# A change to a kernel

A Trainium2 kernel in Tile for eight cores. Each change is traced through the code before it is run; then its result is given, and at the end why.

## The inputs

From the reference program:

~~~python
kernel_name = 'mk_conv_preact_d2_conv_nchw512_8159a9'
_drawn_inputs = setup_float32
def setup_float32(seed: int = 0):
    np.random.seed(seed)
    _w = jnp.asarray
    def _rec_inputs():
        import jax
        import jax.numpy as jnp
        _gk = jax.random.key(0)
        x = -0.0005207 + 1.001 * jax.random.normal(jax.random.fold_in(_gk, 1), (1, 512, 64, 64), jnp.float32)
        return x
    x = _rec_inputs()
    def _L0_conv_setup():
        import jax, jax.numpy as jnp
        import numpy as np
        HEADS = 8
        def _conv1x1(x, w, gain):
            return jnp.einsum('bcxy,oc->boxy', x, w * gain)
        key = jax.random.key(0)
        ks = jax.random.split(key, 5)
        B, C, H, W = (1, 512, 64, 64)
        dim_inner = 512
        fmap = jax.random.normal(ks[0], (B, C, H, W), jnp.float32)
        wq = jax.random.normal(ks[1], (dim_inner, C), jnp.float32)
        wk = jax.random.normal(ks[2], (dim_inner, C), jnp.float32)
        wv = jax.random.normal(ks[3], (dim_inner, C), jnp.float32)
        wo = jax.random.normal(ks[4], (C, dim_inner), jnp.float32)
        return {'fmap': fmap, 'wq': wq, 'wk': wk, 'wv': wv, 'wo': wo}
    _L0_conv_all = _L0_conv_setup()
    _L0_conv_in = {k: v for k, v in _L0_conv_all.items() if k in ('wq', 'wk', 'wv', 'wo', )}
    del _L0_conv_all
    def _L1_conv_setup():
        import jax, jax.numpy as jnp
        import numpy as np
        SCOPE = 63
        IN_CHANNELS = 512
        DAMP = 0.12
        STD = 8.0
        def _mexican_hat(scope, damping, std):
            x = jnp.arange(scope, dtype=jnp.float32) - (scope - 1) / 2.0
            norm = damping * (2.0 / (jnp.sqrt(3.0 * std) * np.pi ** 0.25))
            k = norm * (1.0 - (x / std) ** 2) * jnp.exp(-x ** 2 / (2.0 * std ** 2))
            return k[None, None, :]
        def _pad_roll(k, in_channels, scope):
            pad_left = (in_channels - scope) // 2
            pad_right = in_channels - scope - pad_left
            padded = jnp.concatenate([jnp.zeros((pad_left,), k.dtype), k, jnp.zeros((pad_right,), k.dtype)])
            return jnp.roll(padded, in_channels // 2 + 1)
        key = jax.random.key(0)
        activations = jax.random.normal(key, (32, IN_CHANNELS, 56, 56), dtype=jnp.float32)
        inhibition_filter = _mexican_hat(SCOPE, DAMP, STD)
        return {'activations': activations, 'inhibition_filter': inhibition_filter}
    _L1_conv_all = _L1_conv_setup()
    _L1_conv_in = {k: v for k, v in _L1_conv_all.items() if k in ('inhibition_filter', )}
    del _L1_conv_all
    return {
        "x": x,
        "L0_conv_wq": _L0_conv_in["wq"],
        "L0_conv_wk": _L0_conv_in["wk"],
        "L0_conv_wv": _L0_conv_in["wv"],
        "L0_conv_wo": _L0_conv_in["wo"],
        "L1_conv_inhibition_filter": _L1_conv_in["inhibition_filter"],
    }
def setup_float32(seed=0):
    import zlib
    import numpy as np
    out = dict(_drawn_inputs(seed))
    spreads = {}
    factors = {}
    for name, (base, spread) in spreads.items():
        noise = np.random.default_rng([zlib.crc32(name.encode()), seed]).standard_normal(out[name].shape)
        drawn = base * np.exp(spread * noise) if base else spread * noise
        out[name] = jnp.asarray(drawn.astype(out[name].dtype))
    for name, factor in factors.items():
        out[name] = (out[name] * factor).astype(out[name].dtype)
    return out
def setup_inputs():
    return {k: jnp.asarray(v).astype(jnp.bfloat16) for k, v in setup_float32(0).items()}
~~~

## The kernel

This version passes the check below. Parts that the changes do not touch are left out, as marked.

~~~python
import numpy as np
import ml_dtypes
from concourse import mybir, bass
from concourse.kernels.custom_comms.operand import get_peer_info
from concourse.libnrt import ArmIdentity
BF = mybir.dt.bfloat16
F32 = mybir.dt.float32
ALL = [list(range(8))]
AF = mybir.ActivationFunctionType
ALU = mybir.AluOpType
AX = mybir.AxisListType
ET = mybir.EngineType
GAIN = 1.0 / float(np.sqrt(512.0))
EPS = 1e-5
NT = 8
SAFE = 200.0
CORE = ("core_a", "core_b", "hbm")
def input_shard_spec():
    return {
        "L0_conv_wq": (CORE, None),
        "L0_conv_wk": (CORE, None),
        "L0_conv_wv": (CORE, None),
    }
_PA = {}
def _logical_to_pa(l):
    if not _PA:
        for k in range(128):
            a = ArmIdentity(k, n=128)
            _PA[a.logical] = a.pa
    return _PA[l]
def _consts():
    p = np.arange(128)
    g1 = (p[:, None] // 32 == np.arange(4)[None, :]) / 32.0
# ... lines 34 to 43 left out
def kernel(tc, ins, outs):
# ... lines 45 to 47 left out
    wq, wk, wv, wo = (ins["L0_conv_" + n] for n in ("wq", "wk", "wv", "wo"))
# ... lines 49 to 52 left out
    with (
        tc.sbuf_pool(name="sb", bufs=1) as sb,
        tc.sbuf_pool(name="pp", bufs=28) as pp,
        tc.sbuf_pool(name="wk", bufs=2) as wkp,
        tc.tile_pool(name="dr", bufs=1, space=bass.MemoryType.DRAM) as dr,
# ... lines 58 to 60 left out
    ):
        ct = sb.tile([128, 276], F32, name="ct")
        G1, K8, Q32 = ct[:, 0:4], ct[0:32, 4:12], ct[0:32, 12:140]
        GM2, SEL2 = ct[:, 140:148], ct[0:8, 148:276]
        sel8 = sb.tile([8, 1024], BF, name="sel8")
        ident = sb.tile([128, 128], BF, name="ident")
        wqk_sb = sb.tile([128, 512], BF, name="wqk_sb")
        wv_sb = sb.tile([64, 512], BF, name="wv_sb")
        wo_sb = sb.tile([128, 4, 512], BF, name="wo_sb")
        woT = sb.tile([64, 8, 512], BF, name="woT")
        xs = sb.tile([128, 2048], BF, name="xs")
        xbig = sb.tile([128, NT * 2048], BF, name="xbig")
        xt = [xbig[:, t * 2048:(t + 1) * 2048].rearrange("p (k f) -> p k f", k=4) for t in range(NT)]
        big = [xbig[:, m * 4096:(m + 1) * 4096].rearrange("p (r f) -> p r f", r=8) for m in range(4)]
        xres = sb.tile([128, 4, 512], BF, name="xres")
        wT = sb.tile([128, 4, 192], BF, name="wT")
        wS = sb.tile([128, 4, 192], BF, name="wS")
        bv = sb.tile([64, 1], F32, name="bv")
        epsg = sb.tile([128, 1], F32, name="epsg")
        nbqk = sb.tile([128, 1], F32, name="nbqk")
        fr2 = sb.tile([128, 512], BF, name="fr2")
        gate = dr.tile([1, 2], F32, name="gate")
        qTa = sb.tile([128, NT * 512], BF, name="qTa")
        qT = [qTa[:, t * 512:(t + 1) * 512] for t in range(NT)]
        slowT = sb.tile([64, NT * 512], BF, name="slowT")
        um = sb.tile([128, 256], mybir.dt.uint8, name="um")
        zero = sb.tile([128, 256], BF, name="zero")
        oh8 = sb.tile([64, 8, 8], F32, name="oh8")
        mx = sb.tile([128, NT, 8], F32, name="mx")
        flag = sb.tile([1, 1], mybir.dt.int32, name="flag")
        Vr = sb.tile([128, 32, 64], BF, name="Vr")
        AAr = sb.tile([8, 512], F32, name="AAr")
        AAh = [sb.tile([8, 2, 2, 128], BF, name=f"AAh{i}") for i in range(3)]
        kTa = sb.tile([128, NT, 256], BF, name="kTa")
        kT = [kTa[:, t, :].rearrange("p (g j) -> p g j", g=2) for t in range(NT)]
        Vpa = sb.tile([128, NT * 4, 65], BF, name="Vpa")
        Vp = [Vpa[:, t * 4:(t + 1) * 4, :] for t in range(NT)]
        oTa = sb.tile([64, NT * 512], BF, name="oTa")
        oT = [oTa[:, t * 512:(t + 1) * 512] for t in range(NT)]
        rx = [sb.tile([64, 8, 64], BF, name=f"rx{t}") for t in range(NT)]
        x2 = sb.tile([128, 4, 512], F32, name="x2")
        x2b = xs[:].rearrange("p (k f) -> p k f", k=4)
        Ts = sb.tile([128, 4, 384], BF, name="Ts")
        own = wo_sb
        ones2 = sb.tile([128, 2], BF, name="ones2")
        fr = sb.tile([128, 512], BF, name="fr")
        Tt = sb.tile([128, 384], BF, name="Tt")
        scr = dr.tile([128, 512], BF, name="scr")
        gst = sb.tile([32, 2], F32, name="gst")
        gmine = sb.tile([4, 2], F32, name="gmine")
        gst2 = sb.tile([8, 8, 8], F32, name="gst2")
        gmine2 = sb.tile([8, 8], F32, name="gmine2")
        s12 = sb.tile([128, NT, 4, 2], F32, name="s12")
        s12p = sb.tile([128, 4, 2], F32, name="s12p")
        epst = sb.tile([128, 1], F32, name="epst")
        with tc.collective(replica_groups=ALL, shared_outs=[gst[:], gst2[:]] + [r[:] for r in rx] + [xbig[:]],
# ... lines 117 to 120 left out
            with tc.manual_schedule(engines={ET.PE, ET.Activation, ET.DVE, ET.SP, ET.Pool}):
# ... lines 122 to 142 left out
                def load_chunk(t, ks=range(4)):
                    for k in ks:
                        nc.sync.dma_start(out=xt[t][:, k, :].rearrange("p (c u) -> p c u", c=8), in_=xk[t, :, k])
                load_chunk(0, (0, 1, 2))
                warm = ps_s.tile([128, 2, 512], F32, name="warm", tag="S")
                def warm_pe(n, wide=512):
                    for _ in range(n):
                        nc.tensor.matmul(warm[:, 0, 0:wide], fr[:, 0:128], fr[:, 0:wide], start=True, stop=True)
                warm_pe(8)
                pw = ps_m.tile([128, 4, 128], BF, name="pw", tag="misc")
                pv = ps_m.tile([128, 4, 64], BF, name="pv", tag="misc")
# ... lines 154 to 156 left out
                st1 = wkp.tile([128, 4, 6], F32, name="st1")
                mv1 = wkp.tile([128, 2], F32, name="mv1")
# ... lines 159 to 162 left out
                pg = ps_m.tile([128, 512], F32, name="pg", tag="misc")
# ... lines 164 to 189 left out
                def var_of(ms, tag):
                    var = wkp.tile([128, 4], F32, name="var" + tag)
                    m2 = wkp.tile([128, 4], F32, name="m2" + tag)
                    nc.vector.tensor_tensor(m2[:], ms[:, :, 0], ms[:, :, 0], ALU.mult)
                    nc.vector.tensor_tensor(var[:], ms[:, :, 1], m2[:], ALU.subtract)
                    nc.vector.tensor_scalar_max(var[:], var[:], 0.0)
                    return var, m2
                gk = wkp.tile([32, 4, 2], F32, name="gk")
                nc.vector.tensor_tensor(gk[:], K8.rearrange("g (k s) -> g k s", s=2),
                                        gst[:].unsqueeze(1).broadcast_to([32, 4, 2]), ALU.mult)
                pg2 = ps_m.tile([128, 512], F32, name="pg2", tag="misc")
                nc.tensor.matmul(pg2[:, 0:8], Q32, gk[:].rearrange("g k s -> g (k s)"), start=True, stop=True)
                warm_pe(5)
                ms1 = sb.tile([128, 4, 2], F32, name="ms1")
                nc.vector.tensor_copy(ms1[:].rearrange("p k s -> p (k s)"), pg2[:, 0:8])
                var1, lv1 = var_of(ms1, "1")
                r1 = sb.tile([128, 4], F32, name="r1")
                nc.scalar.activation(lv1[:], var1[:], AF.Ln, bias=epsg[:], scale=512.0)
                nc.scalar.activation(r1[:], lv1[:], AF.Exp, scale=-0.5)
                mh = sb.tile([128, 4, 2], BF, name="mh")
                nc.vector.tensor_copy(mh[:, :, 0], ms1[:, :, 0])
                nc.vector.tensor_tensor(mh[:, :, 1], ms1[:, :, 0], mh[:, :, 0], ALU.subtract)
                pq0 = [ps_m.tile([128, 512], F32, name=f"pq0{h}", tag="misc") for h in range(2)]
                pb = ps_s.tile([128, 2, 512], F32, name="pb", tag="S")[:, 0, :]
# ... lines 214 to 219 left out
                for k in range(4):
                    nc.tensor.matmul(pb[0:64, 4:6], wS[:, k, 128:192], mh[:, k, :], start=False, stop=(k == 3),
                                     skip_group_check=True)
                nc.vector.tensor_reduce(nbqk[:], pb[:, 0:2], AX.X, ALU.add, negate=True)
                def qkv_pieces(t):
                    box = {}
                    def qk_mm():
                        if t < 2:
                            ph_ = pq0
                            if t == 1:
                                ph_ = [ps_m.tile([128, 512], F32, name=f"pq1{h}", tag="misc") for h in range(2)]
                                for h in range(2):
                                    for k in range(4):
                                        nc.tensor.matmul(ph_[h][:, 0:256], wS[:, k, 0:128],
                                                         xt[1][:, k, h * 256:(h + 1) * 256], start=(k == 0), stop=(k == 3))
                            q0 = qT[t][0:64, :].rearrange("d (h j) -> d h j", h=2)
                            q1 = qT[t][64:128, :].rearrange("d (h j) -> d h j", h=2)
                            nq, nk = nbqk[0:64, :], nbqk[64:128, :]
                            pa_, pb_ = ph_
                            nc.vector.tensor_scalar(q0[:, 0], pa_[0:64, 0:256], nq, None, ALU.add)
                            nc.scalar.activation(q0[:, 1], pb_[0:64, 0:256], AF.Identity, bias=nq)
                            nc.vector.tensor_scalar(kT[t][0:64, 0], pa_[64:128, 0:128], nk, None, ALU.add)
                            nc.scalar.activation(kT[t][0:64, 1], pb_[64:128, 0:128], AF.Identity, bias=nk)
                            nc.vector.tensor_scalar(kT[t][64:128, 0], pa_[64:128, 128:256], nk, None, ALU.add)
                            nc.scalar.activation(kT[t][64:128, 1], pb_[64:128, 128:256], AF.Identity, bias=nk)
                            nc.vector.tensor_copy(q1[:, 0], q0[:, 0])
                            nc.vector.tensor_copy(q1[:, 1], q0[:, 1])
                            if t == 0:
                                nc.vector.tensor_reduce(bv[:], pb[0:64, 4:6], AX.X, ALU.add)
                                warm_pe(5)
                        else:
                            p = ps_m.tile([128, 512], F32, name="pqk", tag="misc")
                            for k in range(4):
                                nc.tensor.matmul(p[:], wS[:, k, 0:128], xt[t][:, k, :], start=(k == 0), stop=(k == 3))
                            pk = p[64:128, :].rearrange("p (a b j) -> p a b j", b=2, j=128)
                            nc.vector.tensor_scalar(qT[t][0:64, :], p[0:64, :], nbqk[0:64, :], None, ALU.add)
                            nc.vector.tensor_scalar(kT[t][0:64], pk[:, :, 0, :], nbqk[64:128, :], None, ALU.add)
                            nc.vector.tensor_scalar(kT[t][64:128], pk[:, :, 1, :], nbqk[64:128, :], None, ALU.add)
                            nc.vector.tensor_copy(qT[t][64:128, :], qT[t][0:64, :])
                        box["qs"] = wkp.tile([64, 512], BF, name="qsq", bufs=3)
                        nc.vector.tensor_tensor(box["qs"][:], qT[t][0:64, :], qT[t][0:64, :], ALU.mult)
                        box["ks"] = wkp.tile([128, 2, 128], BF, name="ksq", bufs=3)
                        nc.gpsimd.tensor_tensor(box["ks"][:], kT[t], kT[t], ALU.mult)
                    def v_mm():
                        v = ps_m.tile([128, 512], F32, name="pvv", tag="misc")
                        for jb in range(4):
                            for k in range(4):
                                nc.tensor.matmul(v[:, jb * 64:(jb + 1) * 64], xt[t][:, k, jb * 128:(jb + 1) * 128],
                                                 wS[:, k, 128:192], start=(jb == 0 and k == 0), stop=(k == 3),
                                                 skip_group_check=True)
                        nc.vector.tensor_copy(Vr[:, 4 * t:4 * t + 4, :], v[:, 0:256].rearrange("p (j d) -> p j d", d=64))
                    def aa_mm():
                        v = ps_m.tile([128, 8], F32, name="paa8", tag="misc")
                        for jb in range(4):
                            nc.tensor.matmul(v[:, jb:jb + 1], box["qs"][:, jb * 128:(jb + 1) * 128],
                                             ones2[0:64, 0:1], start=(jb == 0), stop=True, skip_group_check=True)
                        for g in range(2):
                            nc.tensor.matmul(v[:, 4 + 2 * g:6 + 2 * g], box["ks"][:, g, :], ones2[:],
                                             start=False, stop=True, skip_group_check=True)
                        w = wkp.tile([128, 4], F32, name="wj", bufs=3)
                        nc.scalar.activation(w[:], v[:, 0:4], AF.Exp, scale=-0.125)
                        nc.vector.tensor_copy(mx[:, t, :], v[:])
                        nc.gpsimd.tensor_tensor(Vp[t][:, :, 0:64], Vr[:, 4 * t:4 * t + 4, :],
                                                w[:].unsqueeze(2).broadcast_to([128, 4, 64]), ALU.mult)
                        nc.gpsimd.tensor_copy(Vp[t][:, :, 64], w[:])
                    return [(1050, qk_mm), (550, v_mm), (220, aa_mm)]
                P = {}
                acc = {}
                def QK(b, t, g):
                    s = ps_s.tile([128, 2, 512], F32, name="S", tag="S")
                    for h in range(2):
                        r = slice(64 * h, 64 * h + 64)
                        nc.tensor.matmul(s[:, h, :], kT[t][r, g, :], qT[b][r, :], start=True, stop=True)
                    pt = pp.tile([128, 2, 512], BF, name="P", tag="P")
                    nc.scalar.activation(pt[:], s[:], AF.Exp, scale=0.25)
                    P[(b, t, g)] = pt
                def AV(b, t, g):
                    if b not in acc:
                        acc[b] = [ps_a.tile([128, 512], F32, name=f"acc{h}", tag=f"acc{h}") for h in range(2)]
                    pt = P.pop((b, t, g))
                    first = (t == 0 and g == 0)
                    last = (t == NT - 1 and g == 1)
                    for e in range(2):
                        jb = 2 * g + e
                        for i in range(4):
                            if b == NT - 1:
                                nc.tensor.matmul(acc[b][0][:, i * 65:(i + 1) * 65], pt[:, e, i * 128:(i + 1) * 128],
                                                 Vp[t][:, jb, :], start=(first and e == 0 and i == 0),
                                                 stop=(last and e == 1), skip_group_check=True)
                                continue
                            for h in range(2):
                                r = slice(64 * h, 64 * h + 64)
                                nc.tensor.matmul(acc[b][h][:, i * 65:(i + 1) * 65], pt[r, e, i * 128:(i + 1) * 128],
                                                 Vp[t][r, jb, :], start=(first and e == 0 and i == 0),
                                                 stop=(last and e == 1), skip_group_check=True)
                def finish(b):
                    a0, a1 = acc.pop(b)
                    if b == NT - 1:
                        so = a0[:, 0:260].rearrange("p (i d) -> p i d", d=65)
                    else:
                        so = wkp.tile([128, 4, 65], F32, name="so")[:]
                        sof = so.rearrange("p i d -> p (i d)")
                        nc.vector.tensor_copy(sof, a0[:, 0:260])
                        nc.vector.tensor_tensor(sof, sof, a1[:, 0:260], ALU.add)
                    rc = wkp.tile([128, 4], F32, name="rc")
                    nc.vector.reciprocal(rc[:], so[:, :, 64])
                    on = wkp.tile([128, 4, 64], BF, name="on")
                    nc.vector.tensor_tensor(on[:], so[:, :, 0:64], rc[:].unsqueeze(2).broadcast_to([128, 4, 64]), ALU.mult)
                    if b < 3:
                        nc.vector.copy_predicated(on[:].rearrange("p i d -> p (i d)"), um[:], zero[:])
                    def tr():
                        p = ps_m.tile([64, 512], BF, name="ptr", tag="misc")
                        for i in range(4):
                            nc.tensor.transpose(p[:, i * 128:(i + 1) * 128], on[:, i, :], ident[:])
                        nc.vector.scalar_tensor_tensor(oT[b], p[:], bv[:], slowT[:, b * 512:(b + 1) * 512],
                                                       ALU.subtract, ALU.add)
                        cc.remote_dma_broadcast_einops(rx[b][:], oT[b], remote_sem=s_a2a[b],
                                                       rearrange="R d (S u) -> S d R u")
                        cc.wait_inc(s_a2a[b], 16, acquire=[rx[b][:]])
                    return tr
                def proj_pieces(b):
                    box = {}
                    def part(m):
                        if m == 0:
                            box["p"] = ps_m.tile([128, 4, 64], F32, name="py", tag="misc")
                        for h in range(8):
                            nc.tensor.matmul(box["p"][:, m, :], woT[:, h, m * 128:(m + 1) * 128], rx[b][:, h, :],
                                             start=(m == 0 and h == 0), stop=(h == 7), skip_group_check=True)
                        if m == 3:
                            proj_end(b, box["p"])
                    return [lambda m=m: part(m) for m in range(4)]
                def proj_end(b, p):
                    sl = slice(b * 64, b * 64 + 64)
                    for m in range(4):
                        nc.vector.scalar_tensor_tensor(x2[:, m, sl], p[:, m, :], GAIN, xres[:, m, sl], ALU.mult, ALU.add,
                                                       accum_out=s12[:, b, m, 0:1])
                        jk = wkp.tile([128, 64], F32, name="junk", tag=f"junk{m}")
# ... lines 357 to 365 left out
                def wo_piece(m):
                    def f():
                        p = ps_m.tile([64, 8, 128], BF, name="pwo", tag="misc")
                        for h in range(8):
                            nc.tensor.transpose(p[:, h, :], wo_sb[:, m, h * 64:(h + 1) * 64], ident[:])
                        nc.vector.tensor_copy(woT[:, :, m * 128:(m + 1) * 128], p[:])
                    return (600, f, None)
                def range_flag():
                    mr = wkp.tile([128, 1], BF, name="mr")
                    nc.vector.tensor_reduce(mr[:], mx[:].rearrange("p t c -> p (t c)"), AX.X, ALU.max)
                    p = ps_m.tile([128, 512], F32, name="pfl", tag="misc")
                    nc.tensor.matmul(p[0:1, 0:128], mr[:], ident[:], start=True, stop=True)
                    m1 = wkp.tile([1, 1], F32, name="m1")
                    nc.vector.tensor_reduce(m1[:], p[0:1, 0:128], AX.X, ALU.max)
                    nc.vector.tensor_scalar(flag[:], m1[:], SAFE, None, ALU.is_le)
                def true_max_path():
                    safe = nc.values_load(flag[0:1, 0:1], engines=[ET.PE, ET.Activation, ET.DVE, ET.Pool, ET.SP], min_val=0, max_val=1)
                    with tc.If(safe == 0, preferred_fallthrough_block=True):
                        paa = ps_m.tile([8, 512], F32, name="paa", tag="misc")
                        for t in range(NT):
                            sq = wkp.tile([64, 512], F32, name="sqf")
# ... lines 387 to 394 left out
                        for e in range(2):
                            nc.vector.tensor_copy(oTa[:, e * 2048:(e + 1) * 2048],
                                                  kTa[64 * e:64 * e + 64].rearrange("p t j -> p (t j)"))
                        def logits(s, i, t):
                            for e in range(2):
                                nc.tensor.matmul(s[:, e, 0:256], qTa[0:64, bass.ds(i * 128, 128)],
                                                 oTa[:, bass.ds(t * 256 + e * 2048, 256)],
                                                 start=True, stop=False)
                                for n_, a in enumerate(AAh):
                                    nc.tensor.matmul(s[:, e, 0:256].rearrange("p (g j) -> p g j", g=2),
                                                     sel8[:, bass.ds(t * 128, 128)], a[:, :, e, :],
                                                     start=False, stop=(n_ == 2))
                        mc = wkp.tile([128, NT], F32, name="mc")
                        nm = wkp.tile([128, 1], F32, name="nm")
                        sums = wkp.tile([128, NT], F32, name="sums")
                        rs = wkp.tile([128, 1], F32, name="rs")
                        os_ = wkp.tile([128, 64], BF, name="os")
                        pt = wkp.tile([128, 2, 256], BF, name="pts")
                        pj = wkp.tile([128, 4, 128], BF, name="pjs")
                        with tc.For_i(0, 32, 1) as i:
                            with tc.For_i(0, NT, 1) as t:
                                s = ps_s.tile([128, 2, 512], F32, name="Ss", tag="S")
# ... lines 417 to 420 left out
                            ac = ps_m.tile([128, 64], F32, name="acs", tag="misc")
                            nc.tensor.matmul(ac[:], zero[:, 0:128], zero[:, 0:64], start=True, stop=False, skip_group_check=True)
                            with tc.For_i(0, NT, 1) as t:
                                s = ps_s.tile([128, 2, 512], F32, name="Ss", tag="S")
# ... lines 425 to 427 left out
                                pq = ps_m.tile([128, 4, 128], BF, name="pqs", tag="misc")
# ... lines 429 to 438 left out
                            po = ps_m.tile([64, 128], BF, name="pos", tag="misc")
# ... lines 440 to 452 left out
                fill = []
                for t in range(NT):
                    fill += [(c, f, (t, i)) for i, (c, f) in enumerate(qkv_pieces(t))]
                fill += [wo_piece(m) for m in range(4)]
                delayed = []
                guarded = []
                hold = [0]
                ran = set()
                step_of = {}
                popped_at = {}
                def fill_ready(n):
                    if not fill:
                        return False
                    key = fill[0][2]
                    if key is None:
                        return True
                    if key[1] == 2 and popped_at.get((key[0], 0), n) > n - 2:
                        return False
                    return key[0] <= steps_t(n) + 2
                def steps_t(n):
                    return max(steps[min(n, len(steps) - 1)][:2])
                def pop_fill(n):
                    c, f, key = fill.pop(0)
                    popped_at[key] = n
                    f()
                    ran.add(key)
                    return c
                def run_av(n):
                    b, t, g = avq.pop(0)
                    AV(b, t, g)
                    if t == NT - 1 and g == 1:
                        tr = finish(b)
                        delayed.append((n + 2, 300, tr))
                        for i_, f_ in enumerate(proj_pieces(b)):
                            delayed.append((n + 9 + i_, 320, f_))
                        hold[0] = n + 1
                pop_fill(-2)
                bud = 0
                guard_at = None
                for n, (b, t, g) in enumerate(steps):
                    while (max(b, t), 0) not in ran:
                        bud -= pop_fill(n)
                    if guard_at is None and (NT - 1, 2) in ran:
                        range_flag()
                        guard_at = n + 4
                    if guard_at == n:
                        true_max_path()
                        guarded.append(n)
                    QK(b, t, g)
                    step_of[(b, t, g)] = n
                    bud = min(bud + 620, 1400)
                    while bud > 0:
                        if delayed and delayed[0][0] <= n:
                            _, c, f = delayed.pop(0)
                            f()
                            bud -= c
                        elif fill_ready(n) and not (fill[0][2] is None and avq and step_of.get(avq[0], n) <= n - 12):
                            bud -= pop_fill(n)
                        elif avq and n >= hold[0] and step_of.get(avq[0], 10 ** 9) <= n - 2 and (avq[0][1], 2) in ran and (
                                guarded or avq[0] != (0, NT - 1, 1)):
                            run_av(n)
                            bud -= 300
                        else:
                            break
                n = len(steps)
                while avq:
                    run_av(n)
                wt2 = ps_s.tile([128, 2, 512], F32, name="wt2", tag="S")
                def warm2(n):
                    for _ in range(n):
                        nc.tensor.matmul(wt2[:, 0, :], fr[:, 0:128], fr[:], start=True, stop=True)
                for i, (_, _, f) in enumerate(delayed):
                    warm2(3 if i == 0 else 6 if i == 1 else 0)
                    f()
                warm2(2)
                ph = ps_m.tile([128, 512], F32, name="ph", tag="misc")
# ... lines 529 to 534 left out
                ph2 = ps_m.tile([128, 512], F32, name="ph2", tag="misc")
                nc.tensor.matmul(ph2[:, 0:64], SEL2, gst2[:].rearrange("g r f -> g (r f)"), start=True, stop=True)
                warm2(6)
                ms2 = sb.tile([128, 4, 2], F32, name="ms2")
# ... lines 539 to 541 left out
                r2 = sb.tile([128, 4], F32, name="r2")
                nc.scalar.activation(lv2[:], var2[:], AF.Ln, bias=epst[:])
                nc.scalar.activation(r2[:], lv2[:], AF.Exp, scale=-0.5)
                mb2 = sb.tile([128, 4], BF, name="mb2")
# ... lines 546 to 548 left out
                pbt = [ps_s.tile([128, 2, 512], F32, name=f"pbias{h}", tag="S") for h in range(2)]
                for m in range(4):
                    pc = ps_m.tile([128, 512], F32, name="pc", tag="misc")
# ... lines 552 to 559 left out
                for arm in tc.SwitchCoreId([ET.Pool, ET.SP], n=128):
# ... lines 561 to 567 left out
                    else:
                        cnt = 0
                        cc.wait_entry_barrier(synchronizes=[big[0]])
                        for q in range(1, 8):
                            info = get_peer_info(_logical_to_pa(arm.logical + q), arm.pa)
                            cnt += bin(info.peer_dma_mask).count("1")
                        def put_own(m):
                            nc.sync.dma_start(out=of[m * 128:(m + 1) * 128, 0:512], in_=own[:, m, :])
                        def put_big(m):
                            cc.wait_inc(s_out[m], cnt, acquire=[big[m]])
                            nc.sync.dma_start(out=of[m * 128:(m + 1) * 128, 512:4096],
                                              in_=big[m][:, 1:8, :].rearrange("p r f -> p (r f)"))
# ... lines 580 to 588 left out
~~~

## The check

Each version is built for the chip and then run in the instruction-level simulator with its race detector on. The run must end, and the outputs must be finite and agree with the reference within bounds. A version can fail by a data race, a semaphore race, a deadlock, NaN or inf, wrong values, a read of memory that it has not written, or a refusal by the build. The simulator fills memory that was never written with NaN and refuses most reads of bytes that still belong to an earlier tile. Tile gives a tile its slot at its first write; tiles of one tag take their slots in the order in which the code first writes them, while other ready work may be reordered; a deadlock over slots is found when the kernel is built.

## Change 1, to the kernel above

~~~diff
--- before.py
+++ after.py
@@ -52,7 +52,7 @@
     ident_d = nc.inline_tensor(np.eye(128).astype(ml_dtypes.bfloat16), name="constb")
     with (
         tc.sbuf_pool(name="sb", bufs=1) as sb,
-        tc.sbuf_pool(name="pp", bufs=28) as pp,
+        tc.sbuf_pool(name="pp", bufs=29) as pp,
         tc.sbuf_pool(name="wk", bufs=2) as wkp,
         tc.tile_pool(name="dr", bufs=1, space=bass.MemoryType.DRAM) as dr,
         tc.psum_pool(name="ps", bufs=2) as ps_s,
@@ -199,7 +199,7 @@
                                         gst[:].unsqueeze(1).broadcast_to([32, 4, 2]), ALU.mult)
                 pg2 = ps_m.tile([128, 512], F32, name="pg2", tag="misc")
                 nc.tensor.matmul(pg2[:, 0:8], Q32, gk[:].rearrange("g k s -> g (k s)"), start=True, stop=True)
-                warm_pe(5)
+                warm_pe(3)
                 ms1 = sb.tile([128, 4, 2], F32, name="ms1")
                 nc.vector.tensor_copy(ms1[:].rearrange("p k s -> p (k s)"), pg2[:, 0:8])
                 var1, lv1 = var_of(ms1, "1")
@@ -210,7 +210,8 @@
                 nc.vector.tensor_copy(mh[:, :, 0], ms1[:, :, 0])
                 nc.vector.tensor_tensor(mh[:, :, 1], ms1[:, :, 0], mh[:, :, 0], ALU.subtract)
                 pq0 = [ps_m.tile([128, 512], F32, name=f"pq0{h}", tag="misc") for h in range(2)]
-                pb = ps_s.tile([128, 2, 512], F32, name="pb", tag="S")[:, 0, :]
+                pbs = ps_s.tile([128, 2, 512], F32, name="pb", tag="S")
+                pb, pbv = pbs[:, 0, :], pbs[:, 1, :]
                 for k in range(4):
                     nc.vector.tensor_scalar(wS[:, k, :], wT[:, k, :], r1[:, k:k + 1], None, ALU.mult)
                     nc.tensor.matmul(pb[:, 0:2], wS[:, k, 0:128], mh[:, k, :], start=(k == 0), stop=(k == 3))
@@ -218,71 +219,70 @@
                         nc.tensor.matmul(pq0[h][:, 0:256], wS[:, k, 0:128], xt[0][:, k, h * 256:(h + 1) * 256],
                                          start=(k == 0), stop=(k == 3))
                 for k in range(4):
-                    nc.tensor.matmul(pb[0:64, 4:6], wS[:, k, 128:192], mh[:, k, :], start=False, stop=(k == 3),
-                                     skip_group_check=True)
+                    nc.tensor.matmul(pbv[0:64, 4:6], wS[:, k, 128:192], mh[:, k, :], start=(k == 0), stop=(k == 3))
                 nc.vector.tensor_reduce(nbqk[:], pb[:, 0:2], AX.X, ALU.add, negate=True)
                 def qkv_pieces(t):
                     box = {}
-                    def qk_mm():
-                        if t < 2:
-                            ph_ = pq0
-                            if t == 1:
-                                ph_ = [ps_m.tile([128, 512], F32, name=f"pq1{h}", tag="misc") for h in range(2)]
-                                for h in range(2):
-                                    for k in range(4):
-                                        nc.tensor.matmul(ph_[h][:, 0:256], wS[:, k, 0:128],
-                                                         xt[1][:, k, h * 256:(h + 1) * 256], start=(k == 0), stop=(k == 3))
+                    def qk_mm(half=1):
+                        if t == 0:
                             q0 = qT[t][0:64, :].rearrange("d (h j) -> d h j", h=2)
                             q1 = qT[t][64:128, :].rearrange("d (h j) -> d h j", h=2)
                             nq, nk = nbqk[0:64, :], nbqk[64:128, :]
-                            pa_, pb_ = ph_
+                            pa_, pb_ = pq0
                             nc.vector.tensor_scalar(q0[:, 0], pa_[0:64, 0:256], nq, None, ALU.add)
                             nc.scalar.activation(q0[:, 1], pb_[0:64, 0:256], AF.Identity, bias=nq)
                             nc.vector.tensor_scalar(kT[t][0:64, 0], pa_[64:128, 0:128], nk, None, ALU.add)
+                            nc.scalar.activation(q1[:, 1], pb_[0:64, 0:256], AF.Identity, bias=nq)
+                            nc.vector.tensor_copy(q1[:, 0], q0[:, 0])
+                            nc.vector.tensor_scalar(kT[t][64:128, 0], pa_[64:128, 128:256], nk, None, ALU.add)
                             nc.scalar.activation(kT[t][0:64, 1], pb_[64:128, 0:128], AF.Identity, bias=nk)
-                            nc.vector.tensor_scalar(kT[t][64:128, 0], pa_[64:128, 128:256], nk, None, ALU.add)
                             nc.scalar.activation(kT[t][64:128, 1], pb_[64:128, 128:256], AF.Identity, bias=nk)
-                            nc.vector.tensor_copy(q1[:, 0], q0[:, 0])
-                            nc.vector.tensor_copy(q1[:, 1], q0[:, 1])
-                            if t == 0:
-                                nc.vector.tensor_reduce(bv[:], pb[0:64, 4:6], AX.X, ALU.add)
-                                warm_pe(5)
+                            nc.vector.tensor_reduce(bv[:], pbv[0:64, 4:6], AX.X, ALU.add)
+                            warm_pe(4)
                         else:
-                            p = ps_m.tile([128, 512], F32, name="pqk", tag="misc")
-                            for k in range(4):
+                            if half == 0:
+                                box["p"] = ps_m.tile([128, 512], F32, name="pqk", tag="misc")
+                            p = box["p"]
+                            for k in (2 * half, 2 * half + 1):
                                 nc.tensor.matmul(p[:], wS[:, k, 0:128], xt[t][:, k, :], start=(k == 0), stop=(k == 3))
+                            if half == 0:
+                                return
                             pk = p[64:128, :].rearrange("p (a b j) -> p a b j", b=2, j=128)
                             nc.vector.tensor_scalar(qT[t][0:64, :], p[0:64, :], nbqk[0:64, :], None, ALU.add)
                             nc.vector.tensor_scalar(kT[t][0:64], pk[:, :, 0, :], nbqk[64:128, :], None, ALU.add)
+                            nc.vector.tensor_copy(qT[t][64:128, :], qT[t][0:64, :])
                             nc.vector.tensor_scalar(kT[t][64:128], pk[:, :, 1, :], nbqk[64:128, :], None, ALU.add)
-                            nc.vector.tensor_copy(qT[t][64:128, :], qT[t][0:64, :])
                         box["qs"] = wkp.tile([64, 512], BF, name="qsq", bufs=3)
                         nc.vector.tensor_tensor(box["qs"][:], qT[t][0:64, :], qT[t][0:64, :], ALU.mult)
                         box["ks"] = wkp.tile([128, 2, 128], BF, name="ksq", bufs=3)
                         nc.gpsimd.tensor_tensor(box["ks"][:], kT[t], kT[t], ALU.mult)
-                    def v_mm():
-                        v = ps_m.tile([128, 512], F32, name="pvv", tag="misc")
-                        for jb in range(4):
+                    def v_mm(half):
+                        if half == 0:
+                            box["v"] = ps_m.tile([128, 512], F32, name="pvv", tag="misc")
+                        v = box["v"]
+                        for jb in (2 * half, 2 * half + 1):
                             for k in range(4):
                                 nc.tensor.matmul(v[:, jb * 64:(jb + 1) * 64], xt[t][:, k, jb * 128:(jb + 1) * 128],
                                                  wS[:, k, 128:192], start=(jb == 0 and k == 0), stop=(k == 3),
                                                  skip_group_check=True)
-                        nc.vector.tensor_copy(Vr[:, 4 * t:4 * t + 4, :], v[:, 0:256].rearrange("p (j d) -> p j d", d=64))
+                        if half == 1:
+                            for g in range(2):
+                                nc.tensor.matmul(v[:, 256 + 2 * g:258 + 2 * g], box["ks"][:, g, :], ones2[:],
+                                                 start=False, stop=True, skip_group_check=True)
+                            nc.vector.tensor_copy(mx[:, t, 4:8], v[:, 256:260])
+                            nc.vector.tensor_copy(Vr[:, 4 * t:4 * t + 4, :], v[:, 0:256].rearrange("p (j d) -> p j d", d=64))
                     def aa_mm():
-                        v = ps_m.tile([128, 8], F32, name="paa8", tag="misc")
+                        v = ps_m.tile([128, 4], F32, name="paa8", tag="misc")
                         for jb in range(4):
                             nc.tensor.matmul(v[:, jb:jb + 1], box["qs"][:, jb * 128:(jb + 1) * 128],
                                              ones2[0:64, 0:1], start=(jb == 0), stop=True, skip_group_check=True)
-                        for g in range(2):
-                            nc.tensor.matmul(v[:, 4 + 2 * g:6 + 2 * g], box["ks"][:, g, :], ones2[:],
-                                             start=False, stop=True, skip_group_check=True)
                         w = wkp.tile([128, 4], F32, name="wj", bufs=3)
                         nc.scalar.activation(w[:], v[:, 0:4], AF.Exp, scale=-0.125)
-                        nc.vector.tensor_copy(mx[:, t, :], v[:])
+                        nc.vector.tensor_copy(mx[:, t, 0:4], v[:])
                         nc.gpsimd.tensor_tensor(Vp[t][:, :, 0:64], Vr[:, 4 * t:4 * t + 4, :],
                                                 w[:].unsqueeze(2).broadcast_to([128, 4, 64]), ALU.mult)
                         nc.gpsimd.tensor_copy(Vp[t][:, :, 64], w[:])
-                    return [(1050, qk_mm), (550, v_mm), (220, aa_mm)]
+                    return qk_mm, v_mm, aa_mm
                 P = {}
                 acc = {}
                 def QK(b, t, g):
@@ -369,10 +369,11 @@
                         for h in range(8):
                             nc.tensor.transpose(p[:, h, :], wo_sb[:, m, h * 64:(h + 1) * 64], ident[:])
                         nc.vector.tensor_copy(woT[:, :, m * 128:(m + 1) * 128], p[:])
-                    return (600, f, None)
+                    return f
+                mr = sb.tile([128, 1], BF, name="mr")
+                def range_max():
+                    nc.vector.tensor_reduce(mr[:], mx[:].rearrange("p t c -> p (t c)"), AX.X, ALU.max)
                 def range_flag():
-                    mr = wkp.tile([128, 1], BF, name="mr")
-                    nc.vector.tensor_reduce(mr[:], mx[:].rearrange("p t c -> p (t c)"), AX.X, ALU.max)
                     p = ps_m.tile([128, 512], F32, name="pfl", tag="misc")
                     nc.tensor.matmul(p[0:1, 0:128], mr[:], ident[:], start=True, stop=True)
                     m1 = wkp.tile([1, 1], F32, name="m1")
@@ -450,79 +451,159 @@
                     seq += [(b, t) for t in range(NT)]
                 steps = [(b, t, g) for b, t in seq for g in range(2)]
                 avq = [(b, t, g) for b in range(NT) for t in range(NT) for g in range(2)]
-                fill = []
-                for t in range(NT):
-                    fill += [(c, f, (t, i)) for i, (c, f) in enumerate(qkv_pieces(t))]
-                fill += [wo_piece(m) for m in range(4)]
-                delayed = []
-                guarded = []
-                hold = [0]
-                ran = set()
-                step_of = {}
-                popped_at = {}
-                def fill_ready(n):
-                    if not fill:
-                        return False
-                    key = fill[0][2]
-                    if key is None:
-                        return True
-                    if key[1] == 2 and popped_at.get((key[0], 0), n) > n - 2:
-                        return False
-                    return key[0] <= steps_t(n) + 2
-                def steps_t(n):
-                    return max(steps[min(n, len(steps) - 1)][:2])
-                def pop_fill(n):
-                    c, f, key = fill.pop(0)
-                    popped_at[key] = n
-                    f()
-                    ran.add(key)
-                    return c
-                def run_av(n):
-                    b, t, g = avq.pop(0)
-                    AV(b, t, g)
-                    if t == NT - 1 and g == 1:
-                        tr = finish(b)
-                        delayed.append((n + 2, 300, tr))
+                SEM, QKC, SW, EXPC = 0.19, 0.265, 0.11, 0.905
+                need = {}
+                for n, (b, t, g) in enumerate(steps):
+                    for c in (b, t):
+                        need.setdefault(c, n)
+                fns = [qkv_pieces(t) for t in range(NT)]
+                st = dict(pe=21.3, mode=128, dve=21.3, misc=[0.0, 0.0], acc=0.0)
+                qk_done, v_done, v_ready, exp_end, step_of = {}, {}, {}, {}, {}
+                xr = [20.0 + 2.92 * c for c in range(NT)]
+                todo = {(k, t) for t in range(NT) for k in ("qA", "qB", "vA", "vB", "aa")} - {("qA", 0)}
+                todo |= {("wo", m) for m in range(4)}
+                later = []
+                guard = dict(stage=0, n=0)
+                def spend(cost, mode, start=0.0):
+                    st["pe"] = max(st["pe"], start) + (SW if mode != st["mode"] else 0.0) + cost
+                    st["mode"] = mode
+                def dve(dur):
+                    st["dve"] = max(st["dve"], st["pe"] + SEM) + dur
+                    return st["dve"]
+                def slot():
+                    return st["misc"].pop(0)
+                def cands(n):
+                    out = []
+                    for c, (rd, cost, mode, sl, f) in enumerate(later[:1]):
+                        out.append((-1, rd, cost, mode, sl, ("late", c)))
+                    for t in range(NT):
+                        if ("qA", t) in todo:
+                            out.append((3 * t, xr[t], 0.53, 128, True, ("qA", t)))
+                        elif ("qB", t) in todo:
+                            out.append((3 * t, xr[t], 0.53, 128, False, ("qB", t)))
+                        if ("vA", t) in todo and t in qk_done:
+                            out.append((3 * t + 1.5, qk_done[t] + 0.7, 0.27, 128, True, ("vA", t)))
+                        elif ("vB", t) in todo and t in qk_done:
+                            out.append((3 * t - 0.5, qk_done[t] + 1.1, 0.3, 128, False, ("vB", t)))
+                        elif ("aa", t) in todo and t in v_done:
+                            out.append((3 * t + 1, qk_done[t] + 0.6, 0.1, 64, True, ("aa", t)))
+                    for m in range(4):
+                        if ("wo", m) in todo:
+                            out.append((30 + m, 46.0, 0.55, 128, True, ("wo", m)))
+                            break
+                    if avq:
+                        a = avq[0]
+                        if a in step_of and a[1] in v_ready and (guard["stage"] == 3 or a != (0, NT - 1, 1)):
+                            rd = max(exp_end[step_of[a]] + 0.1, v_ready[a[1]], st["acc"] if a[1:] == (0, 0) else 0)
+                            lag = n - step_of[a]
+                            out.append((-2 if lag > 24 else 10 if lag > 16 else 28, rd, 0.29, 128 if a[0] == NT - 1 else 64,
+                                        False, ("av", a)))
+                    return sorted(out, key=lambda o: o[0])
+                def run(o, n):
+                    _, rd, cost, mode, sl, (kind, a) = o
+                    start = max(rd, slot()) if sl else rd
+                    spend(cost, mode, start)
+                    todo.discard((kind, a))
+                    if kind == "late":
+                        later.pop(0)[4]()
+                    elif kind == "qA":
+                        fns[a][0](0)
+                    elif kind == "qB":
+                        fns[a][0](1)
+                        qk_done[a] = dve(1.66)
+                        if a:
+                            st["misc"].append(qk_done[a])
+                        dve(0.34)
+                    elif kind == "vA":
+                        fns[a][1](0)
+                    elif kind == "vB":
+                        fns[a][1](1)
+                        v_done[a] = dve(0.4) + 0.1
+                        st["misc"].append(st["dve"])
+                    elif kind == "aa":
+                        fns[a][2]()
+                        exp_end[n] += 0.06
+                        v_ready[a] = max(exp_end[n], st["pe"] + SEM) + 1.0
+                        st["misc"].append(max(exp_end[n], dve(0.07)) + 0.1)
+                    elif kind == "wo":
+                        wo_piece(a)()
+                        st["misc"].append(dve(0.6))
+                    elif kind == "av":
+                        avq.pop(0)
+                        AV(*a)
+                        if a[1] == NT - 1 and a[2] == 1:
+                            finish_block(a[0])
+                def finish_block(b):
+                    tr = finish(b)
+                    st["acc"] = dve(1.0)
+                    t_on = dve(0.9 if b < 3 else 0.55) + 0.1
+                    def do_tr():
+                        tr()
+                        st["misc"].append(dve(0.67))
+                        t_rx = st["dve"] + 1.8
                         for i_, f_ in enumerate(proj_pieces(b)):
-                            delayed.append((n + 9 + i_, 320, f_))
-                        hold[0] = n + 1
-                pop_fill(-2)
-                bud = 0
-                guard_at = None
+                            later.append((t_rx, 0.28, 64, i_ == 0, lambda i_=i_, f_=f_: do_proj(i_, f_)))
+                    def do_proj(i_, f_):
+                        f_()
+                        if i_ == 3:
+                            st["misc"].append(dve(0.6))
+                            dve(0.6)
+                    later.append((t_on, 0.28, 128, True, do_tr))
+                run((0, 0, 0.0, 128, False, ("qB", 0)), -1)
+                qk_done[0] = 22.4
                 for n, (b, t, g) in enumerate(steps):
-                    while (max(b, t), 0) not in ran:
-                        bud -= pop_fill(n)
-                    if guard_at is None and (NT - 1, 2) in ran:
+                    for c in (b, t):
+                        for kind in ("qA", "qB"):
+                            if (kind, c) in todo:
+                                run([o for o in cands(n) if o[5] == (kind, c)][0], n)
+                    if guard["stage"] == 0 and not any(k == "aa" for k, _ in todo):
+                        range_max()
+                        dve(0.14)
+                        guard.update(stage=1, n=n)
+                    elif guard["stage"] == 1 and n >= guard["n"] + 2:
+                        slot()
                         range_flag()
-                        guard_at = n + 4
-                    if guard_at == n:
+                        spend(0.1, 128)
+                        st["misc"].append(dve(0.3))
+                        guard.update(stage=2, n=n)
+                    elif guard["stage"] == 2 and n >= guard["n"] + 4:
                         true_max_path()
-                        guarded.append(n)
+                        guard.update(stage=3, n=n)
                     QK(b, t, g)
                     step_of[(b, t, g)] = n
-                    bud = min(bud + 620, 1400)
-                    while bud > 0:
-                        if delayed and delayed[0][0] <= n:
-                            _, c, f = delayed.pop(0)
-                            f()
-                            bud -= c
-                        elif fill_ready(n) and not (fill[0][2] is None and avq and step_of.get(avq[0], n) <= n - 12):
-                            bud -= pop_fill(n)
-                        elif avq and n >= hold[0] and step_of.get(avq[0], 10 ** 9) <= n - 2 and (avq[0][1], 2) in ran and (
-                                guarded or avq[0] != (0, NT - 1, 1)):
-                            run_av(n)
-                            bud -= 300
-                        else:
+                    spend(QKC, 64, max(exp_end.get(n - 2, 0) + 0.07, qk_done[b] + 0.1, qk_done[t] + 0.1))
+                    exp_end[n] = max(exp_end.get(n - 1, 0), st["pe"] + SEM) + EXPC
+                    while True:
+                        lim = exp_end[n] - SEM - QKC
+                        pick = None
+                        for o in cands(n):
+                            pr, rd, cost, mode, sl, (kind, a) = o
+                            start = max(st["pe"], rd, st["misc"][0] if sl and st["misc"] else 0.0)
+                            if sl and not st["misc"]:
+                                continue
+                            end = start + cost + (SW if mode != st["mode"] else 0) + (SW if mode != 64 else 0)
+                            urgent = kind in ("qA", "qB") and n >= need[a] - 5 and start <= exp_end[n] - 0.3
+                            if pr == -2 or end <= lim or (urgent and st["pe"] < lim - 0.1):
+                                pick = o
+                                break
+                        if pick is None:
                             break
+                        run(pick, n)
                 n = len(steps)
                 while avq:
-                    run_av(n)
+                    run([o for o in cands(n) if o[5][0] == "av"][0], n)
+                delayed = []
+                while later:
+                    delayed.append(later.pop(0)[4])
+                assert not todo, todo
                 wt2 = ps_s.tile([128, 2, 512], F32, name="wt2", tag="S")
                 def warm2(n):
                     for _ in range(n):
                         nc.tensor.matmul(wt2[:, 0, :], fr[:, 0:128], fr[:], start=True, stop=True)
-                for i, (_, _, f) in enumerate(delayed):
-                    warm2(3 if i == 0 else 6 if i == 1 else 0)
+                warm2(3)
+                delayed[0]()
+                warm2(6)
+                for _, _, _, _, f in later:
                     f()
                 warm2(2)
                 ph = ps_m.tile([128, 512], F32, name="ph", tag="misc")
~~~

### Trace

1. Hunks in order.
   - `pp` goes from 28 to 29 slots of `P` [128, 2, 512] BF.
   - `warm_pe(5)` becomes `warm_pe(3)`.
   - `pb` keeps half 0 of its "S" tile; the v bias columns move to half 1, `pbv`.
   - `qk_mm`, `v_mm` and `aa_mm` are split or rewritten: "misc" tiles `pqk`, `pvv`, `paa8`; SBUF `qT`, `kT`, `mx`, `Vr`.
   - `wo_piece` returns `f`; `mr` moves from `wkp` to `sb`; `range_max` is separated out.
   - The budget scheduler is replaced by a time model (`todo`, `later`, `st`, `guard`) that fixes program order only.
   - The tail runs `delayed[0]()` and then what is in `later`.

2. Space. One more `P` is 2*512*2 = 2048 bytes per partition.
   - Large `sb` tiles: ct 1104, sel8 2048, ident 256, wqk and wv 2048, wo 4096, woT 8192, xs 4096, xbig 32768, xres 4096, wT and wS 3072, fr2 1024, qTa 8192, slowT 8192, um, zero, oh8 and mx 1280, Vr 4096, AAr 2048, AAh 3072, kTa 4096, Vpa 4160, oTa 8192, rx 8192, x2 8192, Ts 3072, fr 1024, Tt 768. With the small ones this is about 128,600.
   - `pp` is 29*2048 = 59,392.
   - Printed `wkp` tiles come to about 19,400: qsq 3072, ksq 1536, so 2080, on 1024, junk 2048, sqf 4096, pts and pjs 4096, the rest small.
   - The sum is about 207,400 against about 208 KiB, the usable size the Trainium skill gives under SBUF.
   - Some `wkp` tiles are in omitted lines, so the margin of about 5.5 KB is not fully proven. The printed lines show no overflow.

3. Bias banks. Is `pbv` cleared properly? `pbv[0:64, 4:6]` has `start=(k == 0)`, and half 1 of a [128, 2, 512] F32 tile is its own 2 KiB bank. Under PSUM, the Trainium skill says a first matmul clears its bank's bits on the quadrants it writes, so the `pb` group in the other bank is untouched. `nc.vector.tensor_reduce(bv[:], pbv[0:64, 4:6], AX.X, ALU.add)` reads exactly those columns. The tile shares "S" with `warm`, two tiles as before.

4. `qk_mm` for t = 0. The new `nc.scalar.activation(q1[:, 1], pb_[0:64, 0:256], AF.Identity, bias=nq)` reads partitions 0-63, takes its bias from 0-63 and writes 64-127. Input and bias agree in partitions, and start partitions are multiples of 32. Writers of `qT[0][64:128]`: columns 0-255 by the DVE copy from `q0[:, 0]`, columns 256-511 by this activation. All 512 columns are covered. `kT` has its four quarters written as before.

5. `qk_mm` for t >= 1. Half 0 issues k = 0, 1 with start at 0; half 1 issues k = 2, 3 with stop at 3, into `box["p"]`. Can another matmul clear the bank between? The tile stays live until the DVE reads after half 1, so another tile gets another bank. t = 1 now uses the [128, 512] form; `pk` splits columns into (a, b, 128), so b = 0 and 1 supply key blocks 0, 2 and 1, 3, as t >= 2 did already.

6. `v_mm`. The first matmul (jb = 0, k = 0) clears the bank's bits. Half 1 then writes 256:258 and 258:260 with `start=False`: the bits there are clear, so they overwrite. `box["ks"]` is written by GpSimd in qB, and vB is a candidate only with `t in qk_done`, set by qB. `mx[:, t, 4:8]` comes from vB and `mx[:, t, 0:4]` from aa, so all eight columns exist before `range_max`, which waits for `not any(k == "aa" ...)`. aa itself needs `v_done`, set in vB.

7. "misc" slots, modelled as two entries. qA takes one until qB; vA takes one until vB; aa and wo return theirs at once; proj piece 0 holds one until piece 3. Can a forced qA pop an empty list? That needs two other open tiles. py can open only after block 0 finishes, hence after all q work. Two vA tiles open together would need vA(t+1) chosen over vB(t), whose priority 3t-0.5 is ahead of 3t+4.5; their costs differ by only 0.03. That is remote, though not excluded by arithmetic alone.

8. Is a "misc" tile open across `true_max_path`, which uses `acs` and `pqs` together? Stage 1 needs every aa done, so every qA/qB and vA/vB pair is closed. `(0, NT - 1, 1)` is barred until stage 3, so no `finish_block` and no py precede it. The If has both slots available at its point in the order. Much of its body is omitted and unchanged.

9. `P` slots. Does an exp wait on an AV placed later on PE? A lag above 24 gives AV priority -2, which is picked without the time limit once V and the guard allow it. During the guard window the head `(0, 7, 1)` can stay barred: range_max, two steps, the flag, four steps. The outstanding count depends on the start of `seq`, which is omitted. With 29 slots and the last chunk at xr[7] = 40.4, about step 20, the count can come near the limit, but no printed line carries it past 29.

10. `qsq` and `ksq` have three slots. A DVE write of qs(t+3) would wait for aa(t). Can q run three chunks ahead? vB(t), aa(t) and vA(t) all rank before qA(t+1) at 3t+3, and they cost 0.1-0.3 against 0.53. They become ready 0.6-1.1 after `qk_done`, so q does not run three chunks ahead in the ordinary flow.

11. The tail. `while later: delayed.append(later.pop(0)[4])` empties the list, and only `delayed[0]()` is called. If block 6 leaves anything, the entries behind the first are dropped, and block 7's projection never happens. If only `do_tr` of block 7 remains, calling it puts four pieces into `later`, and `for _, _, _, _, f in later` runs parts 0 to 3 with `proj_end`. Is block 6 done by the last step?
   - A step leaves about 0.905-0.265 = 0.64 for filler, and an AV costs 0.29, so AV can drain about two per step.
   - Suppose a backlog near 24 at step 40. Up to step 118 there is 78*0.64 = 50. The work for block 6 to finish is 96*0.29 = 28, six blocks of late pieces about 10, wo about 3, and acc waits of perhaps 6: 47 in all.
   - After `finish(6)`, transpose and projection need about 2+1+2+1.5 = 6.5, some seven steps, at priority -1. A finish before about step 119 leaves `later` empty before block 7 ends.
   - The estimate closes it in favour of one entry, with a modest margin.

12. The other tail lists. `while avq` filters "av" candidates: by then `step_of`, `v_ready` and stage 3 hold for every entry. `assert not todo` needs the four wo pieces, which rank before AV at lag up to 16 only when AV's 28 loses to 30+m; they fit once AV is caught up or awaits a block's accumulator. woT is read by the first projection. Could part 0 of block 0 come before some wo? Candidate wo(m) needs time 46.0, near step 26, while block 0 cannot finish until the guard, and its projection comes several µs later. While `(0, 7, 1)` is barred no AV competes, so four pieces of 0.55 plus two switches fit in the guard steps.

13. Weighing. The operands, PSUM bits, `mx` coverage and If slots hold. The riskiest place is `delayed[0]()`, which relies on one entry being left; the priority -1 of `later` in `cands` and the spare PE time close it by estimate. The `P` count and the narrow SBUF margin are smaller doubts. The forecast is a pass.

Verdict before the run: it passes the check (chance of passing: 73 in 100).

### Result

The version read memory that it had not written, or went out of bounds.

~~~text
concourse.bass_interp.WorkerFailure: Worker process crashed during simulation: 1 (exit code 1), 2 (exit code 1), 3 (exit code 1), 5 (exit code 1), 6 (exit code 1), 7 (exit code 1), 8 (exit code 1)
Worker 1 raised RuntimeError: Attempt to read data for sbuf tensor woT_120 (id: 12) accessed memory that's uninitialized
(The other workers' errors are in this exception's `raised`, and on stderr.)
~~~

## Trying a fix

Worker 1 reports an uninitialized read of `woT_120`. Only the four `wo_piece(m)` copies fill `woT`; projection part m reads columns `m * 128` onward. `cands` ranks late work at -1, AV at -2, 10 or 28, and wo at 30+m. In a steady step PE ends QK at `exp_end[n]` - 1.475 and `lim` is `exp_end[n]` - 0.455: a window of 1.02. A wo piece needs 0.55+0.11+0.11 = 0.77; after one AV (0.29) only 0.73 remains. A backlog thus starves wo, while block 0's projection needs only `t_rx`. Replacing the ordered `fill` list set this off. A repair can put all four pieces before any projection. `finish_block`, before it queues `do_tr`, guarantees this. The tail likewise trusts an estimate: it empties `later` but calls only `delayed[0]`.

~~~diff
--- before.py
+++ after.py
@@ -538,4 +538,7 @@
                     st["acc"] = dve(1.0)
                     t_on = dve(0.9 if b < 3 else 0.55) + 0.1
+                    for m in range(4):
+                        if ("wo", m) in todo:
+                            run((30 + m, 46.0, 0.55, 128, True, ("wo", m)), 0)
                     def do_tr():
                         tr()
@@ -602,5 +605,6 @@
                         nc.tensor.matmul(wt2[:, 0, :], fr[:, 0:128], fr[:], start=True, stop=True)
                 warm2(3)
-                delayed[0]()
+                for f in delayed:
+                    f()
                 warm2(6)
                 for _, _, _, _, f in later:
~~~

Block 0 cannot finish before guard stage 3, when every qkv pair is closed and both modelled "misc" slots are back; each forced piece pops one and returns it. All `woT` columns are then written before the first projection. The tail now calls every entry in order and is unchanged with one entry. No storage is added, and the lag rule still bounds `P`. The remaining doubt is a second fault in the rewritten pieces that the early stop hid. Chance of passing: 82 in 100.

The patched version passed the check.

The run confirms that forcing the four pieces in `finish_block` cures the fault; it was not run on a chip. Step 13's tail doubt stays open, since that hunk was not tested alone. "In a steady step" is too wide: 1.02 is the window where QK waits only for `exp_end[n - 2]` and the exps run back to back, and after a step filled to `lim` it is 0.64. "needs only `t_rx`" omits piece 0's slot and the fit test. "The lag rule still bounds `P`" holds only while V and the guard let the head AV run. A wo piece still left when block 0 finishes is now emitted there and no longer placed by the model. Forcing piece `i_` in `do_proj` before its part would give the same order; that was not run.

## Why change 1 failed

Python call order fixes which access comes first, and nothing in `cands` makes a projection piece require its `("wo", m)`. Entries sort by priority, and except for overdue AV and urgent q work the first that fits runs. A rank decides only between candidates that fit, so it cannot stand in for that condition.

Before the change, a ready wo piece in `fill` came ahead of AV unless the AV head lagged 12 steps, and projection pieces became due only nine steps after their block finished.

A chip would be harmed too (not run): the code multiplies bytes that are not yet the transposed weights into `x2`.

The trace in hindsight. Step 12 went wrong. It asked the right question, "Could part 0 of block 0 come before some wo?", and closed it by a guess about time. It assumed that in the guard window "no AV competes", without showing that the AV head had already reached `(0, NT - 1, 1)`; with a backlog, earlier AVs still fill those steps.

It also let wo rank before AV "only when AV's 28 loses to 30+m". The sort is ascending, so AV's -2, 10 or 28 comes ahead of every wo entry, at every lag. Its "four pieces of 0.55 plus two switches" was not held against step 11's own 0.64, which one piece with its switches exceeds. Reading the `later` entry at -1, with no test of `todo`, would have shown the missing order.

Step 13 then named `delayed[0]()` as the riskiest place. The patched version calls every entry there, but no run shows that more than one was ever left. The space doubt of step 2 was settled by the build, since the simulator started.

To carry over. When a change replaces a fixed emission order by a priority model, check for each buffer that the reader's candidate tests that its writer has been emitted, or that the writer is otherwise certain to be emitted before the reader, for instance by forcing it out first. A lower priority number or an estimated time does not establish that order.
